# Reordering the vector engine's gated-product and projection-residual work around the token split, with the tensor engine's waits on the gated product divided to match

A Trainium2 kernel in raw Bass, reviewed for correctness before it was run.

## The reference

~~~python
import numpy as np
import jax
import jax.numpy as jnp
def _softmax(x, axis=-1):
    return jax.nn.softmax(x, axis=axis)
def _gelu(x):
    return jax.nn.gelu(x, approximate=True)
def _silu(x):
    return jax.nn.silu(x)
def _sigmoid(x):
    return jax.nn.sigmoid(x)
def _layernorm(x, axis=-1, eps=1e-05):
    m = jnp.mean(x, axis=axis, keepdims=True)
    v = jnp.var(x, axis=axis, keepdims=True)
    return (x - m) / jnp.sqrt(v + eps)
def _scatter_add(tgt, idx, src, axis=0):
    return tgt.at[idx].add(src)
def _segment_sum(src, seg, n):
    return jax.ops.segment_sum(src, seg, n)
kernel_name = 'mk_recurrent_d1_jaxref_r8_319757'
def setup_inputs(seed: int=0):
    np.random.seed(seed)
    _w = jnp.asarray
    def _L0_attn_setup():
        import jax, jax.numpy as jnp
        import numpy as np
        D_MODEL = 128
        N_SCALES = 2
        R_MIN, R_MAX = (0.9, 0.999)
        TH_MIN, TH_MAX = (0.01, 1.0)
        B, S, D_IN = (4, 512, 128)
        D_PER = D_MODEL // N_SCALES
        def _scan_op(q_i, q_j):
            a_i, b_i = q_i
            a_j, b_j = q_j
            return (a_i * a_j, a_j * b_i + b_j)
        key = jax.random.key(seed)
        ks = jax.random.split(key, 16)
        scale = 1.0 / np.sqrt(D_IN)
        inp = {'x': jax.random.normal(ks[0], (B, S, D_IN), jnp.float32)}
        k = 1
        for i in range(N_SCALES):
            inp[f'W_re{i}'] = jax.random.normal(ks[k], (D_IN, D_PER), jnp.float32) * scale
            k += 1
            inp[f'b_re{i}'] = jnp.zeros((D_PER,), jnp.float32)
            inp[f'W_im{i}'] = jax.random.normal(ks[k], (D_IN, D_PER), jnp.float32) * scale
            k += 1
            inp[f'b_im{i}'] = jnp.zeros((D_PER,), jnp.float32)
        inp['W_gate'] = jax.random.normal(ks[k], (D_MODEL, D_MODEL), jnp.float32) * (1.0 / np.sqrt(D_MODEL))
        inp['b_gate'] = jnp.zeros((D_MODEL,), jnp.float32)
        return inp
    _L0_attn_in = _L0_attn_setup()
    def _L0_ffn_setup():
        import jax, jax.numpy as jnp
        import numpy as np
        B, T, D = (1, 128, 128)
        E, S, H = (8, 2, 512)
        key = jax.random.key(seed)
        kx, kg, k1, k2, k3 = jax.random.split(key, 5)
        X = jax.random.normal(kx, (B, T, D), jnp.float32)
        Wg = jax.random.normal(kg, (D, E), jnp.float32) * 0.02
        bg = jnp.zeros((E,), jnp.float32)
        W1 = jax.random.normal(k1, (E, D, H), jnp.float32) * 0.02
        W3 = jax.random.normal(k3, (E, D, H), jnp.float32) * 0.02
        W2 = jax.random.normal(k2, (E, H, D), jnp.float32) * 0.02
        return {'X': X, 'Wg': Wg, 'bg': bg, 'W1': W1, 'W2': W2, 'W3': W3}
    _L0_ffn_in = _L0_ffn_setup()
    _d = {'L0_attn_x': _L0_attn_in['x'], 'L0_attn_W_re0': _L0_attn_in['W_re0'], 'L0_attn_b_re0': _L0_attn_in['b_re0'], 'L0_attn_W_im0': _L0_attn_in['W_im0'], 'L0_attn_b_im0': _L0_attn_in['b_im0'], 'L0_attn_W_re1': _L0_attn_in['W_re1'], 'L0_attn_b_re1': _L0_attn_in['b_re1'], 'L0_attn_W_im1': _L0_attn_in['W_im1'], 'L0_attn_b_im1': _L0_attn_in['b_im1'], 'L0_attn_W_gate': _L0_attn_in['W_gate'], 'L0_attn_b_gate': _L0_attn_in['b_gate'], 'L0_ffn_Wg': _L0_ffn_in['Wg'], 'L0_ffn_bg': _L0_ffn_in['bg'], 'L0_ffn_W1': _L0_ffn_in['W1'], 'L0_ffn_W2': _L0_ffn_in['W2'], 'L0_ffn_W3': _L0_ffn_in['W3']}
    _x0 = _d['L0_attn_x']
    _d['L0_attn_x'] = jax.random.normal(jax.random.fold_in(jax.random.key(seed), 1), (16, 256, 128), dtype=_x0.dtype)
    del _x0
    return _d
def reference(L0_attn_x, L0_attn_W_re0, L0_attn_b_re0, L0_attn_W_im0, L0_attn_b_im0, L0_attn_W_re1, L0_attn_b_re1, L0_attn_W_im1, L0_attn_b_im1, L0_attn_W_gate, L0_attn_b_gate, L0_ffn_Wg, L0_ffn_bg, L0_ffn_W1, L0_ffn_W2, L0_ffn_W3):
    def _L0_attn_ref(x, W_re0, b_re0, W_im0, b_im0, W_re1, b_re1, W_im1, b_im1, W_gate, b_gate):
        import jax, jax.numpy as jnp
        import numpy as np
        D_MODEL = 128
        N_SCALES = 2
        R_MIN, R_MAX = (0.9, 0.999)
        TH_MIN, TH_MAX = (0.01, 1.0)
        B, S, D_IN = (4, 512, 128)
        D_PER = D_MODEL // N_SCALES
        def _scan_op(q_i, q_j):
            a_i, b_i = q_i
            a_j, b_j = q_j
            return (a_i * a_j, a_j * b_i + b_j)
        r_vals = np.linspace(R_MAX, R_MIN, N_SCALES)
        th_vals = np.linspace(TH_MIN, TH_MAX, N_SCALES)
        Ws = [(W_re0, b_re0, W_im0, b_im0), (W_re1, b_re1, W_im1, b_im1)]
        h_scales = []
        for i in range(N_SCALES):
            r = float(r_vals[i])
            theta = float(th_vals[i])
            a_c = np.complex64(r * np.exp(1j * theta))
            W_re, b_re, W_im, b_im = Ws[i]
            b = (x @ W_re + b_re + 1j * (x @ W_im + b_im)).astype(jnp.complex64) * (1.0 - r)
            a = jnp.full(b.shape, a_c, dtype=jnp.complex64)
            _, h = jax.lax.associative_scan(_scan_op, (a, b), axis=1)
            h_scales.append(h.real)
        h = jnp.concatenate(h_scales, axis=-1)
        gate = jax.nn.sigmoid(h @ W_gate + b_gate)
        return gate * h
    def _L0_ffn_ref(X, Wg, bg, W1, W2, W3):
        import jax, jax.numpy as jnp
        import numpy as np
        B, T, D = (1, 128, 128)
        E, S, H = (8, 2, 512)
        logits = jnp.einsum('btd,de->bte', X, Wg) + bg
        topv, topi = jax.lax.top_k(logits, S)
        w = jax.nn.softmax(topv, axis=-1)
        xs = X[:, :, None, :] * w[..., None]
        out = X
        for e in range(E):
            h = jax.nn.silu(jnp.einsum('btsd,dh->btsh', xs, W1[e])) * jnp.einsum('btsd,dh->btsh', xs, W3[e])
            y = jnp.einsum('btsh,hd->btsd', h, W2[e])
            mask = (topi == e)[..., None]
            out = out + jnp.where(mask, y, 0.0).sum(axis=2)
        return out
    x = L0_attn_x
    xn = _layernorm(x, axis=-1)
    s = _L0_attn_ref(xn, L0_attn_W_re0, L0_attn_b_re0, L0_attn_W_im0, L0_attn_b_im0, L0_attn_W_re1, L0_attn_b_re1, L0_attn_W_im1, L0_attn_b_im1, L0_attn_W_gate, L0_attn_b_gate)
    g = _silu(_L0_ffn_ref(xn, L0_ffn_Wg, L0_ffn_bg, L0_ffn_W1, L0_ffn_W2, L0_ffn_W3))
    x = x + s * g
    return x
_drawn_inputs = setup_inputs
def setup_inputs(seed=0):
    import zlib
    import numpy as np
    out = dict(_drawn_inputs(seed))
    spreads = {'L0_attn_b_re0': (0.0, 0.8),
     'L0_attn_b_im0': (0.0, 0.8),
     'L0_attn_b_re1': (0.0, 0.8),
     'L0_attn_b_im1': (0.0, 0.8),
     'L0_attn_b_gate': (0.0, 0.8),
     'L0_ffn_bg': (0.0, 0.8)}
    factors = {'L0_attn_W_re0': 8.0,
     'L0_attn_W_im0': 8.0,
     'L0_attn_W_gate': 8.0,
     'L0_ffn_Wg': 8.0,
     'L0_ffn_W1': 8.0,
     'L0_ffn_W2': 8.0,
     'L0_ffn_W3': 8.0}
    for name, (base, spread) in spreads.items():
        noise = np.random.default_rng([zlib.crc32(name.encode()), seed]).standard_normal(out[name].shape)
        drawn = base * np.exp(spread * noise) if base else spread * noise
        out[name] = jnp.asarray(drawn.astype(out[name].dtype))
    for name, factor in factors.items():
        out[name] = (out[name] * factor).astype(out[name].dtype)
    return out
~~~

## The kernel before

This version passed the check below.

Parts that the change does not touch are left out, as marked.

~~~python
from contextlib import ExitStack
import numpy as np
import concourse.bass as bass
import concourse.mybir as mybir
F32 = mybir.dt.float32
F32R = mybir.dt.float32r
BF16 = mybir.dt.bfloat16
I32 = mybir.dt.int32
U32 = mybir.dt.uint32
ALU = mybir.AluOpType
ACT = mybir.ActivationFunctionType
X = mybir.AxisListType.X
P = 128
B, S, D = 16, 256, 128
TOK = B * S
NT = TOK // P
E, K, HID = 8, 2, 512
NC = HID // P
SC = 2
DP = D // SC
UW = 2 * SC * DP
GT = 8
NG = NT // GT
GB = GT // 2
HT4 = GT // 2
ROW = D + 1
REG = TOK + P
IDLE = E * REG
J = K * TOK // P + E
TURN = 8
TURNS = J // TURN
CT = 4
CHUNKS = NT // CT
PART = NT // (TURNS - 1)
EC = 3 * NC
EW = EC * P
DUMP = K * TOK
EPS = 1e-5
LOWEST = -3.0e38
R_VALS = np.linspace(0.999, 0.9, SC)
TH_VALS = np.linspace(0.01, 1.0, SC)
# ... lines 42 to 53 left out
def build(nc, x, w_re0, b_re0, w_im0, b_im0, w_re1, b_re1, w_im1, b_im1, w_gate, b_gate,
          w_g, b_g, w1, w2, w3, mix, mix_sums, out):
    rows_dram = nc.dram_tensor("rows_dram", (IDLE + P, ROW), F32).ap()
    y_dram = nc.dram_tensor("y_dram", (K * TOK, D), F32).ap()
    xn_dram = nc.dram_tensor("xn_dram", (TOK, D), F32).ap()
# ... lines 59 to 63 left out
    with ctx:
        def keep(name, shape, dt):
            return ctx.enter_context(nc.sbuf_tensor(name, shape, dt))
        def sem(name):
            return ctx.enter_context(nc.semaphore(name))
# ... lines 69 to 72 left out
        banks = [ctx.enter_context(nc.psum_tensor(f"bank{i}", [P, 512], F32)) for i in range(8)]
# ... lines 74 to 78 left out
def dispatch(nc, sem, banks, ident, ew, gated, plan, rows_dram, xn_tiles, x_tiles,
             w_proj, b_proj, w_gate, b_gate, w_g, b_g, w1, w2, w3, mix, mix_sums):
    ctx = ExitStack()
    with ctx:
        def sb(name, shape, dt):
            return ctx.enter_context(nc.sbuf_tensor(name, shape, dt))
        PW = UW + E
# ... lines 86 to 155 left out
        PAIRS = (2, 3, 0, 1)
# ... lines 157 to 175 left out
        gate_ready, tanh_done = sem("gate_ready"), sem("tanh_done")
        tanh_ready, gated_done = sem("tanh_ready"), sem("gated_done")
        route, wg_split = sem("route"), sem("wg_split")
        gap_done, exp_done, weight_done = sem("gap_done"), sem("exp_done"), sem("weight_done")
# ... lines 180 to 186 left out
        FIRST = 2
        N_CONSTS = 8
# ... lines 189 to 292 left out
        def _(act):
# ... lines 294 to 309 left out
                        act.wait_ge(split_lo, 4)
                    act.activation(tanh_t[:, 2 * q + half], gate_bank[half][:], ACT.Tanh, scale=0.5, bias=gbias[:]
                                   ).then_inc(tanh_done, 1)
            def tokens_hi(q):
                for half in range(2):
                    act.wait_ge(xt_ready, q * 2 + half + 1)
                    act.activation(xt_hi[:, half], xt_bank[half][:], ACT.Copy).then_inc(xt_hi_done, 1)
            def h_out(q, tb):
                act.wait_ge(h_ready, q * 2 + tb + 1)
                if q and tb == 0:
                    act.wait_ge(gated_done, q * 2)
                act.activation(h[:].rearrange("p (b t) d -> p t b d", t=2)[:, tb],
                               h_bank[tb][:].rearrange("p (b d) -> p b d", b=GB), ACT.Copy
                               ).then_inc(h_done, 1)
            def h_hi(q):
                for half in range(2):
                    act.wait_ge(ht_ready, q * 2 + half + 1)
                    act.activation(ht_hi[:, half], ht_bank[half][:], ACT.Copy).then_inc(ht_hi_done, 1)
            def projection_hi(q, first, end):
                for n in range(first, end):
                    act.wait_ge(u_ready, q * (GT // 2) + n + 1)
                    p = PAIRS[n]
                    act.activation(u_hi[:, 2 * p:2 * p + 2], u_bank[p][:].rearrange("p (i d) -> p i d", i=2),
                                   ACT.Copy).then_inc(u_hi_done, 1)
            def weighted_rows(q, first, end):
                for n in range(first, end):
                    i, slot = n // K, n % K
                    act.activation(rows[:, q % 2, slot * GT + i, 0:D], xn[:, q % 2, i], ACT.Copy,
                                   scale=weight[:, slot, i:i + 1]).then_inc(row_done, 1)
            def setup():
                act.wait_ge(consts_in, 16 * N_CONSTS)
                act.activation(gate_hi[:], gate_raw, ACT.Copy).then_inc(split_hi, 1)
                act.wait_ge(made, 1)
                act.activation(ident_r[:], ident[:], ACT.Copy).then_inc(split_hi, 1)
                act.wait_ge(mix_in, 16)
                act.activation(mix_hi[:], mix_raw, ACT.Copy).then_inc(mix_hi_done, 1)
                act.wait_ge(hb_ready, 1)
                act.activation(h_bias_hi[:].rearrange("p t d -> p (t d)"), h_bank[0][:, 0:2 * D], ACT.Copy
                               ).then_inc(hb_hi_done, 1)
            for q in range(NG):
                tokens_hi(q)
                if q == 0:
                    setup()
                else:
                    weighted_rows(q - 1, 6 if q > 1 else 4, K * GT)
                weights_hi(2 * q)
                weights_hi(2 * q + 1)
                if q:
                    h_out(q - 1, 0)
                else:
                    projection_hi(0, 0, 2)
                act.wait_ge(gap_done, q + 1)
                act.activation(ratio[:], gap[:], ACT.Exp).then_inc(exp_done, 1)
                if q:
                    h_out(q - 1, 1)
                    h_hi(q - 1)
                else:
                    projection_hi(0, 2, GT // 2)
                act.wait_ge(weight_done, q * 2 + 2)
                if q > 1:
                    act.wait_ge(groups_sent, q - 1)
                weighted_rows(q, 0, 4)
                if q:
                    projection_hi(q, 0, 2)
                    weighted_rows(q, 4, 6)
                    gate_tanh(q - 1)
                    projection_hi(q, 2, GT // 2)
            weighted_rows(NG - 1, 6, K * GT)
            for tb in range(2):
                h_out(NG - 1, tb)
            h_hi(NG - 1)
            gate_tanh(NG - 1)
        @block.vector
        def _(dve):
            def statistics(q, first, end):
                if first == 0:
                    dve.wait_ge(x_in[q % 2], q // 2 * 16 + 16)
                for i in range(first, end):
                    dve.bn_stats(stats[:, i], x_in_sb[:, q % 2, i]).then_inc(stats_done, 1)
            def next_statistics(q, i):
                if q + 1 < NG:
                    statistics(q + 1, i, i + 1)
            def deviation(q):
                dve.wait_ge(stats_done, q * GT + GT)
                dve.sem_inc(stats_seen, 1)
                for i in range(GT):
                    dve.bn_aggr(moments[:, i], stats[:, i]).then_inc(moments_done, 1)
            def variance(q):
                dve.wait_ge(moments_done, q * GT + GT)
                dve.tensor_scalar(var_eps[:], moments[:, :, 1], EPS, None, ALU.add).then_inc(var_done, 1)
            def projection_lo(q, n):
                dve.wait_ge(u_hi_done, q * (GT // 2) + n + 1)
                p = PAIRS[n]
                dve.tensor_tensor(u_lo[:, 2 * p:2 * p + 2], u_bank[p][:].rearrange("p (i d) -> p i d", i=2),
                                  u_hi[:, 2 * p:2 * p + 2].bitcast(F32), ALU.subtract).then_inc(u_lo_done, 1)
            def weights_lo(e):
                if e < FIRST:
                    return
                dve.wait_ge(w_hi_done, e + 1)
                dve.tensor_tensor(ew[:, e * EC:(e + 1) * EC, 1], ew_raw[:, e % 2].rearrange("p (c d) -> p c d", c=EC),
                                  ew[:, e * EC:(e + 1) * EC, 0].bitcast(F32), ALU.subtract
                                  ).then_inc(w_lo_done, 1)
            def h_lo(q, half):
                dve.wait_ge(ht_hi_done, q * 2 + half + 1)
                dve.tensor_tensor(ht_lo[:, half], ht_bank[half][:], ht_hi[:, half].bitcast(F32),
                                  ALU.subtract).then_inc(ht_lo_done, 1)
            def gated_half(q, half):
                dve.wait_ge(tanh_ready, q * 2 + half + 1)
                dve.scalar_tensor_tensor(
                    out=gated[:, q * GT + half * HT4:q * GT + (half + 1) * HT4, :].rearrange("p i d -> p (i d)"),
                    in0=gate_bank[half][:], scalar=1.0,
                    in1=h[:, half * HT4:(half + 1) * HT4].rearrange("p i d -> p (i d)"),
                    op0=ALU.add, op1=ALU.mult).then_inc(gated_done, 1)
            chained = [0]
            def chain(ins):
                ins.then_inc(route, 1)
                chained[0] += 1
            def chain_wait():
                dve.wait_ge(route, chained[0])
            statistics(0, 0, GT)
            deviation(0)
            variance(0)
            for q in range(NG):
                k = q % 2
                dve.wait_ge(rstd_done, q + 1)
                if q > 1:
                    dve.wait_ge(xn_out[k], q // 2 * 16)
                    dve.wait_ge(row_done, (q - 1) * K * GT)
                for i in range(GT):
                    dve.tensor_scalar(xn[:, k, i], x_in_sb[:, k, i], moments[:, i, 0:1], rstd[:, i:i + 1],
                                      ALU.subtract, ALU.mult).then_inc(xn_done, 1)
                if q == 0:
                    dve.wait_ge(split_hi, 2)
                    dve.tensor_tensor(route_hi_lo[:, E:2 * E], proj_raw[:, UW:PW],
                                      route_hi_lo[:, 0:E].bitcast(F32), ALU.subtract).then_inc(split_lo, 1)
                    dve.tensor_tensor(proj_lo[:], proj_raw[:, 0:UW], proj_hi[:].bitcast(F32), ALU.subtract
                                      ).then_inc(split_lo, 1)
                else:
                    if q > 1:
                        gated_half(q - 2, 0)
                        gated_half(q - 2, 1)
                    projection_lo(q - 1, 2)
                    projection_lo(q - 1, 3)
                for half in range(2):
                    dve.wait_ge(xt_hi_done, q * 2 + half + 1)
                    dve.tensor_tensor(xt_lo[:, half], xt_bank[half][:], xt_hi[:, half].bitcast(F32),
                                      ALU.subtract).then_inc(xt_lo_done, 1)
                if q == 0:
                    dve.wait_ge(consts_in, 16 * N_CONSTS)
                    dve.tensor_scalar(gbias[:], gbias_raw, 0.5, None, ALU.mult).then_inc(split_lo, 1)
                    dve.wait_ge(split_hi, 3)
                    dve.tensor_tensor(gate_lo[:], gate_raw, gate_hi[:].bitcast(F32), ALU.subtract
                                      ).then_inc(split_lo, 1)
                    dve.wait_ge(mix_hi_done, 1)
                    dve.tensor_tensor(mix_lo[:], mix_raw, mix_hi[:].bitcast(F32), ALU.subtract
                                      ).then_inc(mix_lo_done, 1)
                    dve.wait_ge(hb_hi_done, 1)
                    dve.tensor_tensor(h_bias_lo[:].rearrange("p t d -> p (t d)"), h_bank[0][:, 0:2 * D],
                                      h_bias_hi[:].rearrange("p t d -> p (t d)").bitcast(F32), ALU.subtract
                                      ).then_inc(hb_lo_done, 1)
                    dve.wait_ge(made, 8)
                dve.wait_ge(logits_ready, q + 1)
                parts = logits_at.rearrange("p (i s e) -> p s i e", s=2, e=E)
                dve.tensor_tensor(logits[:], parts[:, 0], g_bias[:].unsqueeze(1).broadcast_to([P, GT, E]), ALU.add
                                  ).then_inc(logits_done, 1)
                if q + 1 < NG:
                    statistics(q + 1, 0, 1)
                dve.wait_ge(logits_done, q * 2 + 1)
                dve.tensor_tensor(logits[:], parts[:, 1], logits[:], ALU.add).then_inc(logits_done, 1)
                dve.wait_ge(logits_done, q * 2 + 2)
                for s, l in enumerate((logits, logits2)):
                    chain(dve.tensor_reduce(best[:, s], l[:], X, ALU.max))
                    next_statistics(q, 1 + 4 * s)
                    chain_wait()
                    if s:
                        if q:
                            dve.wait_ge(exp_done, q)
                        dve.tensor_tensor(gap[:], best[:, 1], best[:, 0], ALU.subtract).then_inc(gap_done, 1)
                    chain(dve.tensor_tensor(key[:, 0], l[:], best[:, s].unsqueeze(2).broadcast_to([P, GT, E]),
                                            ALU.is_equal))
                    next_statistics(q, 2 + 4 * s)
                    chain_wait()
                    chain(dve.tensor_tensor(key[:, 1], key[:, 0],
                                            first_key[:].unsqueeze(1).broadcast_to([P, GT, E]), ALU.mult))
                    next_statistics(q, 3 + 4 * s)
                    chain_wait()
                    chain(dve.tensor_reduce(best_key[:, s], key[:, 1], X, ALU.max))
                    if s == 0:
                        next_statistics(q, 4)
                    chain_wait()
                    chain(dve.tensor_tensor(chosen[:, s], key[:, 1],
                                            best_key[:, s].unsqueeze(2).broadcast_to([P, GT, E]), ALU.is_equal))
                    chain_wait()
                    if s == 0:
                        chain(dve.scalar_tensor_tensor(out=logits2[:], in0=chosen[:, 0], scalar=LOWEST,
                                                       in1=logits[:], op0=ALU.mult, op1=ALU.add))
                        weights_lo(2 * q)
                        chain_wait()
                if q + 1 < NG:
                    deviation(q + 1)
                    variance(q + 1)
                dve.wait_ge(exp_done, q + 1)
                chain(dve.tensor_scalar(denom[:], ratio[:], 1.0, None, ALU.add))
                chain(dve.tensor_tensor(mask[:, :, 1:GT + 1], chosen[:, 0].rearrange("p i e -> p e i"),
                                        chosen[:, 1].rearrange("p i e -> p e i"), ALU.add))
                chain_wait()
                if q:
                    dve.wait_ge(row_done, q * K * GT)
                dve.reciprocal(weight[:, 0], denom[:]).then_inc(weight_done, 1)
                dve.tensor_tensor_scan(prefix[:].rearrange("p e i -> p (e i)"),
                                       keep_sum[:].rearrange("p e i -> p (e i)"),
                                       mask[:].rearrange("p e i -> p (e i)"), 0.0, ALU.mult, ALU.add
                                       ).then_inc(prefix_done, 1)
                dve.wait_ge(weight_done, q * 2 + 1)
                dve.tensor_tensor(weight[:, 1], ratio[:], weight[:, 0], ALU.mult).then_inc(weight_done, 1)
                if q > 1:
                    dve.wait_ge(groups_sent, q - 1)
                chain(dve.tensor_copy(rows[:, k, :, D].bitcast(U32), dest[:]))
                dve.wait_ge(pos_ready, q + 1)
                chain(dve.tensor_tensor(position[:], pos_at.rearrange("p (e i) -> p e i", e=E),
                                        region[:].unsqueeze(2).broadcast_to([P, E, GT]), ALU.add))
                chain_wait()
                dve.tensor_scalar(dest[:], dest[:], float(GT), None, ALU.add).then_inc(dest_done, 1)
                chain(dve.tensor_tensor(picked[:], chosen[:],
                                        position[:].rearrange("p e i -> p i e").unsqueeze(1)
                                        .broadcast_to([P, K, GT, E]), ALU.mult))
                dve.tensor_copy(mask[:, :, 0], prefix[:, :, GT]).then_inc(counts_in, 1)
                chain_wait()
                with nc.allow_low_precision(reason="a whole number below 2^24, summed in float32"):
                    dve.tensor_reduce(slot_row[:, k], picked[:].rearrange("p s i e -> p (s i) e"), X, ALU.add
                                      ).then_inc(idx_done, 1)
                if q:
                    h_lo(q - 1, 0)
                    h_lo(q - 1, 1)
                projection_lo(q, 0)
                projection_lo(q, 1)
                if q + 1 < NG:
                    weights_lo(2 * q + 1)
                dve.wait_ge(counts_in, q + 1)
            for half in range(2):
                gated_half(NG - 2, half)
            for n in (2, 3):
                projection_lo(NG - 1, n)
            done = [0]
            def then(ins):
                ins.then_inc(planning, 1)
                done[0] += 1
                dve.wait_ge(planning, done[0])
            dve.wait_ge(count_ready, 1)
            then(dve.tensor_copy(count[:], pos_at[0:1, 0:E]))
            then(dve.tensor_scalar(padded[:], count[:], float(P - 1), None, ALU.add))
            then(dve.tensor_scalar(tiles_i[:], padded[:], 7, None, ALU.arith_shift_right))
            then(dve.tensor_copy(tiles_f[:], tiles_i[:]))
            then(dve.tensor_tensor_scan(tile_end[:], keep_sum[0:1, 0, 1:E + 1], tiles_f[:], 0.0,
                                        ALU.mult, ALU.add))
            then(dve.tensor_scalar(jump[:], tiles_f[:], float(-P), float(REG), ALU.mult, ALU.add))
            then(dve.tensor_tensor(passed, steps[:].unsqueeze(2).broadcast_to([1, J, E]),
                                   tile_end[:].unsqueeze(1).broadcast_to([1, J, E]), ALU.is_ge))
            then(dve.tensor_tensor(jumped, passed, jump[:].unsqueeze(1).broadcast_to([1, J, E]),
                                   ALU.mult))
            then(dve.tensor_reduce(plan_f[:, 0], jumped, X, ALU.add))
            then(dve.tensor_reduce(plan_f[:, 1], passed, X, ALU.add))
            then(dve.scalar_tensor_tensor(out=plan_g, in0=steps[:], scalar=float(P), in1=plan_f[:, 0],
                                          op0=ALU.mult, op1=ALU.add))
            dve.tensor_scalar(plan[:, 0:J], plan_g, float(IDLE), None, ALU.min).then_inc(planned, 1)
            dve.tensor_scalar(plan[:, J:2 * J], plan_f[:, 1], float(E - 1), float(2 * EW), ALU.min, ALU.mult
                              ).then_inc(planned, 1)
            dve.tensor_tensor(plan[:, 2 * J:], count[:], region[0:1, :], ALU.add).then_inc(planned, 1)
            weights_lo(E - 1)
            for half in range(2):
                h_lo(NG - 1, half)
            for half in range(2):
                gated_half(NG - 1, half)
        @block.tensor
        def _(pe):
            def product(to, lhs, rhs, first=True, last=True):
                (a_hi, a_lo), (b_hi, b_lo) = lhs, rhs
                pe.matmul(to, a_hi, b_hi, start=first, stop=False, skip_group_check=True)
                pe.matmul(to, a_hi, b_lo, start=False, stop=False, skip_group_check=True)
                return pe.matmul(to, a_lo, b_hi, start=False, stop=last, skip_group_check=True)
            def mixing(q, tb):
                to = h_bank[tb][:].rearrange("p (b d) -> p b d", b=GB)
                for n, b in enumerate((h_bias_hi, h_bias_lo)):
                    pe.matmul(to, ident_r[:], b[:, tb].unsqueeze(1).broadcast_to([P, GB, D]),
                              start=(n == 0), stop=False, skip_group_check=True)
                pe.wait_ge(u_lo_done, (q + 1) * (GT // 2))
                halves = [(0, 1), (1, 0)] if tb else [(0, 0)]
                for i in range(SC):
                    to = h_bank[tb][:].rearrange("p (b s c) -> p b s c", b=GB, s=SC)[:, :, i]
                    terms = [(src, blk, part) for src, blk in halves for part in range(2)]
                    for n, (src, blk, part) in enumerate(terms):
                        at = ((i * 2 + part) * 2 + blk) * P
                        col = (i * 2 + part) * DP
                        u = [t[:].rearrange("p (b t) c -> p t b c", t=2)[:, src, :, col:col + DP]
                             for t in (u_hi, u_lo)]
                        mm = product(to, (mix_hi[:, at:at + P], mix_lo[:, at:at + P]), u,
                                     False, n == len(terms) - 1)
                mm.then_inc(h_ready, 1)
            def tokens_t(q):
                for half in range(2):
                    pe.wait_ge(xn_done, q * GT + (half + 1) * HT4)
                    for i in range(HT4):
                        t = pe.transpose(xt_bank[half][:, i * P:(i + 1) * P], xn[:, q % 2, half * HT4 + i], ident[:])
                    t.then_inc(xt_ready, 1)
            def h_t(q):
                pe.wait_ge(h_done, q * 2 + 2)
                for half in range(2):
                    for i in range(HT4):
                        t = pe.transpose(ht_bank[half][:, i * P:(i + 1) * P], h[:, half * HT4 + i], ident[:])
                    t.then_inc(ht_ready, 1)
            def gate(q):
                if q + 1 < NG:
                    pe.wait_ge(idx_done, q + 2)
                else:
                    pe.wait_ge(planning, 1)
                for half in range(2):
                    pe.wait_ge(ht_lo_done, q * 2 + half + 1)
                    product(gate_bank[half][:], (gate_hi[:], gate_lo[:]), (ht_hi[:, half], ht_lo[:, half])
                            ).then_inc(gate_ready, 1)
            def tanh_back(q):
                for half in range(2):
                    pe.wait_ge(tanh_done, q * 2 + half + 1)
                    for i in range(HT4):
                        t = pe.transpose(gate_bank[half][:, i * P:(i + 1) * P], tanh_t[:, 2 * q + half, i * P:(i + 1) * P],
                                         ident[:])
                    t.then_inc(tanh_ready, 1)
            def projection(q, first, end):
                for n in range(first, end):
                    p = PAIRS[n]
                    for i in (2 * p, 2 * p + 1):
                        half, at = i // HT4, (i % HT4) * P
                        mm = product(u_bank[p][:, (i % 2) * UW:(i % 2 + 1) * UW],
                                     (xt_hi[:, half, at:at + P], xt_lo[:, half, at:at + P]),
                                     (proj_hi[:], proj_lo[:]))
                    mm.then_inc(u_ready, 1)
            def bias_of_h():
                pe.wait_ge(consts_in, 16 * N_CONSTS)
                for tb in range(2):
                    for i in range(SC):
                        mm = pe.matmul(h_bank[0][:, tb * D + i * DP:tb * D + (i + 1) * DP],
                                       sums[:, i * S + tb * P:i * S + (tb + 1) * P],
                                       pbias[:, i * DP:(i + 1) * DP], start=True, stop=True)
                mm.then_inc(hb_ready, 1)
                pe.wait_ge(split_lo, 2)
            pe.wait_ge(made, 1)
            for q in range(NG):
                tokens_t(q)
                if q == 0:
                    bias_of_h()
                if q:
                    pe.wait_ge(idx_done, q)
                if q > 1:
                    pe.wait_ge(gated_done, (q - 1) * 2)
                for i in range(GT):
                    half, at = i // HT4, (i % HT4) * P
                    pe.wait_ge(xt_lo_done, q * 2 + half + 1)
                    to = logits_at[:, 2 * i * E:2 * (i + 1) * E]
                    pe.matmul(to, xt_hi[:, half, at:at + P], route_hi_lo[:], start=True, stop=False,
                              skip_group_check=True)
                    mm = pe.matmul(to[:, 0:E], xt_lo[:, half, at:at + P], route_hi_lo[:, 0:E], start=False,
                                   stop=True, skip_group_check=True)
                mm.then_inc(logits_ready, 1)
                if q:
                    mixing(q - 1, 0)
                    mixing(q - 1, 1)
                else:
                    projection(q, 0, GT // 2)
                pe.wait_ge(prefix_done, q + 1)
                to = pos_at.rearrange("p (e i) -> p e i", e=E)
                pe.matmul(to, before[:], mask[:, :, 1:GT + 1], start=True, stop=False)
                pe.matmul(to, ones_bf[:], prefix[:, :, 0:GT], start=False, stop=True).then_inc(pos_ready, 1)
                if q:
                    h_t(q - 1)
                    projection(q, 0, 2)
                    gate(q - 1)
                    projection(q, 2, GT // 2)
                    tanh_back(q - 1)
                if q == 0:
                    pe.wait_ge(split_hi, 4)
                    pe.wait_ge(split_lo, 4)
                    pe.wait_ge(mix_lo_done, 1)
                    pe.wait_ge(hb_lo_done, 1)
            pe.wait_ge(counts_in, NG)
            pe.wait_ge(gated_done, (NG - 1) * 2)
            pe.wait_ge(idx_done, NG)
            pe.matmul(pos_at[:, 0:E], ones_bf[:], mask[:, :, 0], start=True, stop=True).then_inc(count_ready, 1)
            mixing(NG - 1, 0)
            mixing(NG - 1, 1)
            h_t(NG - 1)
            gate(NG - 1)
            tanh_back(NG - 1)
def experts(nc, sem, banks, ident, ew, gated, plan, rows_dram, y_dram, x_tiles, xn_tiles,
            y_tiles, out_tiles):
    ctx = ExitStack()
    with ctx:
        def sb(name, shape, dt):
            return ctx.enter_context(nc.sbuf_tensor(name, shape, dt))
        row = sb("row", [P, TURN, ROW], F32)
        xt_hi = sb("row_t_hi", [P, 2, P], F32R)
        xt_lo = sb("row_t_lo", [P, 2, P], F32R)
        silu = sb("silu_a", [P, 2, HID], F32)
        hid = sb("hid", [P, 2, HID], F32)
        ht_hi = sb("hid_t_hi", [P, 2, HID], F32R)
        ht_lo = sb("hid_t_lo", [P, 2, HID], F32R)
        y = sb("y", [P, TURN, D], F32)
        x_all = sb("x_all", [P, NT, D], F32)
        xn_all = sb("xn_all", [P, NT, D], F32)
        pair = sb("pair", [P, K, NT, D], F32)
        a_bank, c_bank, ht_bank = banks[0:2], banks[2:4], banks[4:6]
        xt_bank, y_bank = banks[6], banks[7]
        row_in = [sem(f"row_in{k}") for k in range(TURN)]
        y_out = [sem(f"y_out{k}") for k in range(TURN)]
        xt_ready, xt_hi_done, xt_lo_done = sem("e_xt_ready"), sem("e_xt_hi_done"), sem("e_xt_lo_done")
        a_ready, silu_done = sem("a_ready"), sem("silu_done")
        c_ready, hid_done = sem("c_ready"), sem("hid_done")
        ht_ready, ht_hi_done, ht_lo_done = sem("e_ht_ready"), sem("e_ht_hi_done"), sem("e_ht_lo_done")
        y_ready, y_done, y_seen = sem("y_ready"), sem("y_done"), sem("y_seen")
        tail_in, stored = sem("tail_in"), sem("stored")
        pair_in = [sem(f"pair_in{c}") for c in range(CHUNKS)]
        part_sum_done, sum_done, silu2_done = sem("part_sum_done"), sem("sum_done"), sem("silu2_done")
        prod_done, res_done = sem("prod_done"), sem("res_done")
        block = ctx.enter_context(nc.Block())
        def tiles(eng, turn, head=1):
            for g in range(head):
                turn(g)
            with eng.Fori(head, TURNS - 1) as g:
                turn(g)
            turn(TURNS - 1)
        def chunk_of(t, c):
            return t[:, c * CT:(c + 1) * CT, :].rearrange("p i d -> p (i d)")
        def has(j, back):
            return not isinstance(j, int) or 0 <= j - back < J
        def loaded(eng, first, count, most):
            return nc.values_load_multi_w_load_instructions(
                plan[0:1, bass.ds(first, count)], engines=[eng], min_val=0, max_val=most,
                skip_runtime_bounds_check_because="the plan is clamped to this range on the chip")[1]
        def load_pair(eng, c):
            eng.dma_start(pair[:, :, c * CT:(c + 1) * CT, :], y_tiles[:, :, c * CT:(c + 1) * CT, :]
                          ).then_inc(pair_in[c], 16)
        @block.sync
        def _(sp):
            def turn(g):
                starts = loaded(mybir.EngineType.SP, g * TURN, TURN, IDLE)
                for k in range(TURN):
                    if not isinstance(g, int) or g:
                        sp.wait_ge(y_out[k], g * 16)
                    sp.dma_start(row[:, k], rows_dram[bass.ds(starts[k], P), :]).then_inc(row_in[k], 16)
                    if k == TURN // 2 and (not isinstance(g, int) or g):
                        part = bass.ds(g * PART - PART, PART)
                        sp.dma_start(x_all[:, part, :], x_tiles[:, part, :]).then_inc(tail_in, 16)
                        sp.dma_start(xn_all[:, part, :], xn_tiles[:, part, :]).then_inc(tail_in, 16)
            tiles(sp, turn)
            for k in range(TURN):
                sp.wait_ge(y_out[k], 16 * TURNS)
            for c in range(0, CHUNKS, 2):
                load_pair(sp, c)
            for c in range(CHUNKS):
                sp.wait_ge(res_done, c + 1)
                sp.dma_start(out_tiles[:, c * CT:(c + 1) * CT, :], pair[:, 0, c * CT:(c + 1) * CT, :]
                             ).then_inc(stored, 16)
            sp.wait_ge(stored, 16 * CHUNKS)
        @block.gpsimd
        def _(pool):
            with pool.Fori(0, TURNS) as g:
                for k in range(TURN):
                    pool.wait_ge(y_done, g * TURN + k + 1)
                    pool.sem_inc(y_seen, 1)
                    pool.indirect_dma_start(
                        out=y_dram[:, :],
                        out_offset=bass.IndirectOffsetOnAxis(ap=row[:, k, D:ROW].bitcast(U32), axis=0),
                        in_=y[:, k], in_offset=None,
                        bounds_check=DUMP - 1, oob_is_err=False).then_inc(y_out[k], 16)
            pool.wait_ge(tail_in, 32 * (TURNS - 1))
            for c in range(CHUNKS):
                pool.wait_ge(pair_in[c], 16)
                pool.tensor_tensor(chunk_of(pair[:, 1], c), chunk_of(pair[:, 1], c), chunk_of(xn_all, c), ALU.add
                                   ).then_inc(part_sum_done, 1)
        @block.scalar
        def _(act):
            act.preload_act_table(ACT.Silu)
            act.sem_inc(a_ready, 1)
            act.sem_inc(ht_ready, 2)
            def row_hi(j):
                act.wait_ge(xt_ready, j + 2)
                b = (k_of[0] + 1) % 2
                act.activation(xt_hi[:, b], xt_bank[:, 0:P], ACT.Copy).then_inc(xt_hi_done, 1)
            def hidden_hi(j):
                act.wait_ge(ht_ready, j + 2)
                b = (k_of[0] - 1) % 2
                act.activation(ht_hi[:, b], ht_bank[b][:], ACT.Copy).then_inc(ht_hi_done, 1)
            k_of = [-1]
# ... lines 801 to 933 left out
_INS = ["L0_attn_x", "L0_attn_W_re0", "L0_attn_b_re0", "L0_attn_W_im0", "L0_attn_b_im0", "L0_attn_W_re1",
        "L0_attn_b_re1", "L0_attn_W_im1", "L0_attn_b_im1", "L0_attn_W_gate", "L0_attn_b_gate", "L0_ffn_Wg",
        "L0_ffn_bg", "L0_ffn_W1", "L0_ffn_W2", "L0_ffn_W3"]
def kernel(**inputs):
# ... lines 938 to 943 left out
    args = [nc.dram_tensor(name, a.shape, mybir.dt.from_np(a.dtype), kind="ExternalInput").ap()
            for name, a in arrays.items()]
    args.append(nc.dram_tensor("out", (B, S, D), F32, kind="ExternalOutput").ap())
# ... lines 947 to 950 left out
~~~

## The change

The change shortens the path from the transposed tokens to the routing logits. Before the token residual `xt_lo`, the vector engine now does only one projection residual and one gated half. The other projection residual and the other gated half follow it, while the tensor engine computes logits. Half 1 of the gated product goes first, so the logits wait for that half alone, and `mixing` takes over the wait for both halves.

~~~diff
--- before.py
+++ after.py
@@ -444,17 +444,19 @@
                                       route_hi_lo[:, 0:E].bitcast(F32), ALU.subtract).then_inc(split_lo, 1)
                     dve.tensor_tensor(proj_lo[:], proj_raw[:, 0:UW], proj_hi[:].bitcast(F32), ALU.subtract
                                       ).then_inc(split_lo, 1)
                 else:
+                    projection_lo(q - 1, 2)
                     if q > 1:
-                        gated_half(q - 2, 0)
                         gated_half(q - 2, 1)
-                    projection_lo(q - 1, 2)
-                    projection_lo(q - 1, 3)
                 for half in range(2):
                     dve.wait_ge(xt_hi_done, q * 2 + half + 1)
                     dve.tensor_tensor(xt_lo[:, half], xt_bank[half][:], xt_hi[:, half].bitcast(F32),
                                       ALU.subtract).then_inc(xt_lo_done, 1)
+                if q:
+                    projection_lo(q - 1, 3)
+                if q > 1:
+                    gated_half(q - 2, 0)
                 if q == 0:
                     dve.wait_ge(consts_in, 16 * N_CONSTS)
                     dve.tensor_scalar(gbias[:], gbias_raw, 0.5, None, ALU.mult).then_inc(split_lo, 1)
                     dve.wait_ge(split_hi, 3)
@@ -545,9 +547,9 @@
                 projection_lo(q, 1)
                 if q + 1 < NG:
                     weights_lo(2 * q + 1)
                 dve.wait_ge(counts_in, q + 1)
-            for half in range(2):
+            for half in (1, 0):
                 gated_half(NG - 2, half)
             for n in (2, 3):
                 projection_lo(NG - 1, n)
             done = [0]
@@ -591,8 +593,10 @@
                 to = h_bank[tb][:].rearrange("p (b d) -> p b d", b=GB)
                 for n, b in enumerate((h_bias_hi, h_bias_lo)):
                     pe.matmul(to, ident_r[:], b[:, tb].unsqueeze(1).broadcast_to([P, GB, D]),
                               start=(n == 0), stop=False, skip_group_check=True)
+                if q:
+                    pe.wait_ge(gated_done, q * 2)
                 pe.wait_ge(u_lo_done, (q + 1) * (GT // 2))
                 halves = [(0, 1), (1, 0)] if tb else [(0, 0)]
                 for i in range(SC):
                     to = h_bank[tb][:].rearrange("p (b s c) -> p b s c", b=GB, s=SC)[:, :, i]
@@ -658,9 +662,9 @@
                     bias_of_h()
                 if q:
                     pe.wait_ge(idx_done, q)
                 if q > 1:
-                    pe.wait_ge(gated_done, (q - 1) * 2)
+                    pe.wait_ge(gated_done, (q - 1) * 2 - 1)
                 for i in range(GT):
                     half, at = i // HT4, (i % HT4) * P
                     pe.wait_ge(xt_lo_done, q * 2 + half + 1)
                     to = logits_at[:, 2 * i * E:2 * (i + 1) * E]
~~~

## The check

The check is the build for the chip, then a run in the instruction-level simulator with its race detector on. The run must end, and the outputs must be finite and agree with the reference within bounds. The ways it can end:

A. it passes
B. a data race: two accesses to the same memory (SBUF, PSUM or DRAM) that nothing orders, a PSUM bank conflict among them
C. a semaphore race: a wait that different increments can meet, or an increment or clear that is not ordered with a wait and can change what the wait sees
D. deadlock or hang: instructions wait on each other for ever, whether the build finds the cycle, the simulator stops, or the run times out
E. NaN or inf turns up in an output or on the way
F. wrong values: finite, but they differ from the reference by more than the check allows
G. a read of memory that was never written or still holds another tile's data, or an access out of bounds
H. the build refuses the kernel: no space, an operand or instruction that the hardware rules do not allow, or a check of the builder such as low-precision accumulation
I. the chip stops the program with an error

## The review, before the run

NG = 4. The bank assignments are among the omitted lines, so they are inferred here from the waits of the version that passed.

**Counts and deadlock.**
- `gated_done` still rises by two per group, now half 1 and then half 0 in every group but the last, `NG - 1`, which keeps half 0 first.
- At q = 2 the logits wait for 1 and `mixing(1)` waits for 2. At q = 3 the values are 3 and 4. In the tail both `count` and `mixing(3)` wait for 6. The vector engine alone increments, in order, so no threshold can be met by the wrong half.
- `gated_half(q-2, 0)` needs only `tanh_ready`, which `tanh_back(q-2)` raised one trip earlier. It precedes the vector engine's wait on `logits_ready`, so there is no cycle.
- `projection_lo(q-1, 3)` needs `u_hi_done`, which ACT raises before `tokens_hi(q)`. `u_lo_done` keeps its order n = 0, 1, 2, 3.

**SBUF reuse.**
- `xt_lo(q)` is now written before `projection_lo(q-1, 3)`, whose wait used to show that projection n = 3 had finished reading half 0 of `xt_lo`. It is still ordered: ACT waits for `u_ready` in `projection_hi(q-1, 2, 4)`, then runs `tokens_hi(q)`, and the vector engine waits for `xt_hi_done`. Safe.
- `h` is read by the late gated half. ACT's `h_out` holds at `act.wait_ge(gated_done, q * 2)`. Safe.
- `u_lo` is complete before `mixing` reads it, by `pe.wait_ge(u_lo_done, ...)`. Safe.

**PSUM banks.**
- The four `u_bank` entries fill four banks.
- `gate_bank` cannot overlap them, since projections on either side of `gate` are still unread. It cannot overlap `xt_bank` either, since `tokens_t(q+1)` waits only for `xn_done`.
- `gate(NG - 1)` waits for `planning`, so `pos_at` lies in a gate bank. The `idx_done` wait before the logits suggests that logits and `pos_at` share one. The reduced wait `(q - 1) * 2 - 1` covers half 1, so that bank is `gate_bank[1]`, and the logits look properly guarded.
- `h_bank[0]` is not a `u_bank`: in trip 0 `projection(0, 0, GT // 2)` runs without waiting for `hb_lo_done`.
- It is not an `xt_bank`, because `bias_of_h` follows `tokens_t(0)` without waiting for those reads.
- It is not the logits bank, which `mixing` would overwrite unread.
- If `xt_bank` has two banks of its own, only `gate_bank[0]` remains for `h_bank[0]`. The new wait inside `mixing` points the same way: `mixing` touches no other resource that the gated product uses.

**The place that deserves least trust** is the position of that wait. `mixing(q, tb)` first issues two bias matmuls, the first with `start=(n == 0)`, over all 4 × 128 = 512 columns of `h_bank[tb]`. Only afterwards comes `if q: pe.wait_ge(gated_done, q * 2)`.

Take PE trip q = 2. The logits need `gated_done` ≥ 1 and `xt_lo_done` ≥ 6. `mixing(1, 0)` then writes its bias into `h_bank[0]` at once. Meanwhile the vector engine, after `xt_lo`, still has `projection_lo(1, 3)` to do before `gated_half(0, 0)` reads `gate_bank[0]`. Nothing orders that read before the bias write.

The old code was covered because the logits waited for both halves. If the banks are shared as inferred, this is an unordered PE write against a DVE read in one bank, the collision described in the Trainium skill's "PSUM — Partial Sum Buffer". The gate values would be overwritten as well. The tail is safe, because `count` waits for 6 first.

The alternative is that `xt_bank` overlays `u_bank[2:4]` and `h_bank` has banks of its own. Then the new wait is merely conservative and the change passes.

**Numerics, shapes and build.** No operand, dtype or shape changes, and the arithmetic is the same.

Chances: A 29%, B 63%, C 1%, D 2%, E 1%, F 3%, G 1%, H 0%, I 0%.

Forecast: B

## The result

The version failed with a data race.

~~~text
PsumBankConflict: PSUM bank conflict (core 0): PE WRITE(bank4) and the earlier DVE READ(bank4) both use PSUM bank 4, partitions 0-31, and nothing orders them: the earlier instruction is DVE instruction #151 and engine PE is only synchronized with DVE instructions through #149. Two engines may not access one 2048-byte PSUM bank within the same 32-partition quadrant at the same time, reads included and whether or not their bytes overlap (here partitions 0-127 on DVE and 0-127 on PE): the bank is one single-ported RAM per partition and the hardware does not arbitrate. On trn2 the NEFF runs to completion and NRT reports TRAINIUM_NC_ERROR_TYPE_PSUM_COLLISION (NRT_EXEC_COMPLETED_WITH_ERR, code 1004), a colliding read can return corrupted data and a colliding Activation or DVE write is mostly dropped; measured for every pairing of a PE write, an Activation read or write and a DVE read or write in one block, clean across quadrants and across banks. Order the two with a semaphore wait, or put them on different banks. (neuron-cc's scheduler fences such pairs, in a pass concourse does not run; Tile serializes the accesses to each PSUM bank.)
Prior Instruction I-927 : DVE TensorScalarPtr wait:S[tanh_ready]>=1 out=[dt.float32@gated_set:[[4096, 128], [1, 512]]] in=[dt.float32@bank4_set:[[512, 128], [1, 512]], 1, dt.float32@h_set:[[1024, 128], [1, 512]]] op0=AluOpType.add reverse0=False op1=AluOpType.mult reverse1=False apply_transpose=False is_tensor_scalar_addr=False is_scalar_tensor_tensor=True is_tensor_tensor_scan=False negate_second_output=False  update:S[gated_done]++1
Current Instruction I-1378 :  PE Matmult out=[dt.float32@bank4_set:[[512, 128], [1, 512]]] in=[dt.float32r@h_bias_hi_set:[[256, 128], [0, 4], [1, 128]], dt.float32r@ident_r_set:[[128, 128], [1, 128]]] start_tensor_calc=True stop_tensor_calc=False tile_size=(128, 128) tile_position=(0, 0) 
~~~

## The repair

A later version passed the same check. Against the failing version:

~~~diff
--- before.py
+++ after.py
@@ -584,24 +584,24 @@
                 gated_half(NG - 1, half)
         @block.tensor
         def _(pe):
             def product(to, lhs, rhs, first=True, last=True):
                 (a_hi, a_lo), (b_hi, b_lo) = lhs, rhs
                 pe.matmul(to, a_hi, b_hi, start=first, stop=False, skip_group_check=True)
                 pe.matmul(to, a_hi, b_lo, start=False, stop=False, skip_group_check=True)
                 return pe.matmul(to, a_lo, b_hi, start=False, stop=last, skip_group_check=True)
             def mixing(q, tb):
+                if q:
+                    pe.wait_ge(gated_done, q * 2)
                 to = h_bank[tb][:].rearrange("p (b d) -> p b d", b=GB)
                 for n, b in enumerate((h_bias_hi, h_bias_lo)):
                     pe.matmul(to, ident_r[:], b[:, tb].unsqueeze(1).broadcast_to([P, GB, D]),
                               start=(n == 0), stop=False, skip_group_check=True)
-                if q:
-                    pe.wait_ge(gated_done, q * 2)
                 pe.wait_ge(u_lo_done, (q + 1) * (GT // 2))
                 halves = [(0, 1), (1, 0)] if tb else [(0, 0)]
                 for i in range(SC):
                     to = h_bank[tb][:].rearrange("p (b s c) -> p b s c", b=GB, s=SC)[:, :, i]
                     terms = [(src, blk, part) for src, blk in halves for part in range(2)]
                     for n, (src, blk, part) in enumerate(terms):
                         at = ((i * 2 + part) * 2 + blk) * P
                         col = (i * 2 + part) * DP
                         u = [t[:].rearrange("p (b t) c -> p t b c", t=2)[:, src, :, col:col + DP]
~~~

## Which parts matter

Each of these was run through the same check:

- only the part of the repair at lines 593 to 593 (from `to = h_bank[tb][:].rearrange("p (b d) -> p b d", b=GB)`) of the failing version: passed the check
- only the part of the repair at lines 597 to 598 (from `if q:`) of the failing version: failed with a data race, as before

## Why

**The two instructions.** The reader is `I-927`. It waits for `S[tanh_ready]>=1`, reads `bank4` and `h_set`, writes `gated_set` and increments `gated_done`, so it is a `gated_half` call. That function waits for `tanh_ready` at `q * 2 + half + 1`. The value 1 means q = 0 and half = 0, so `gate_bank[0]` is bank 4. In the vector loop this call is `gated_half(q - 2, 0)` at q = 2.

The writer is `I-1378`. It multiplies `h_bias_hi` with `ident_r`, with `start_tensor_calc=True`, into all 512 columns of bank 4. That is the first bias matmul of a `mixing` call.

The candidates narrow to one:
- `mixing(0, ...)` comes before `gate(0)` and `tanh_back(0)`, so it is ordered before the read.
- `mixing(1, 1)` and every later call follow the wait for `gated_done` ≥ 2 that stands inside `mixing(1, 0)`.
- That leaves `mixing(1, 0)` in tensor trip q = 2, so `h_bank[0]` is bank 4 as well.

**Why nothing orders them.** In trip q = 2 the tensor engine passes `pe.wait_ge(gated_done, (q - 1) * 2 - 1)`, which is 1. That covers half 1 only, because the vector engine now does half 1 first. The logits then wait for `xt_lo_done` up to 6, which is the second `xt_lo` write of that trip.

After this write the vector engine still has `projection_lo(q - 1, 3)` and then `gated_half(q - 2, 0)` to do. On the tensor side, `mixing(1, 0)` issues its two bias matmuls at once. Its `pe.wait_ge(gated_done, q * 2)` stands below them.

The message says the tensor engine is synchronized through #149 and the reader is #151. A count of the vector block's printed instructions, leaving out waits and `sem_inc`, puts `xt_lo` half 1 of trip q = 2 at 149, `projection_lo(1, 3)` at 150 and `gated_half(0, 0)` at 151.

Before the change the logits waited for `(q - 1) * 2`, that is for both halves, so the bias matmuls were covered. The change lowered that wait. It put the missing half of the protection behind the first write to the shared bank.

The same order of lines leaves `mixing(2, 0)` exposed in trip q = 3: the logits wait for 3 and the late wait is for 4. No run shows that one, since the check stopped at the first. `mixing(3, 0)` in the tail is covered by `pe.wait_ge(gated_done, (NG - 1) * 2)`.

**The repair.** The lines that count are the two inserted at the top of `mixing`: `if q:` and `pe.wait_ge(gated_done, q * 2)`. For q = 1 they hold the bias matmul until `gated_done` is 2. The second increment comes from `gated_half(0, 0)`, the reading instruction itself. This is a real ordering of the read before the write, so it cures the race.

The runs of parts agree. The insertion alone passed. Removing the later wait alone failed with the same kind of race. With the wait at the top, the lower copy is already met when it is reached, so deleting it is tidying.

**Not settled.** No run shows what values would have come out. The repaired version passed with the reduced logits wait and the new vector order, so those did not need to be undone. Which bank holds the logits is not printed.

## On a chip

Yes, it can do harm. The Trainium skill's page "PSUM — Partial Sum Buffer" and the tool message both say that a TensorE write meeting a VectorE read in one bank and quadrant raises PSUM_COLLISION (status 1004), and that the read can return wrong data. By the code, a bias matmul that lands before the read would also replace the gate values in bank 4; nothing shown tells how often the two would meet in time on a chip.

## The review in hindsight

The review forecast B and named the right lines. The step that decided it was asking where the moved wait stands: "`mixing(q, tb)` first issues two bias matmuls", and "Only afterwards comes `if q: pe.wait_ge(gated_done, q * 2)`". It then gave the trip, q = 2, the thresholds 1 and 6, and the reader, `gated_half(0, 0)` on `gate_bank[0]`. The tool message shows the reader, and its #149 fits the trip and the thresholds.

The bank layout was not printed. The review inferred that `h_bank[0]` shares a bank with `gate_bank[0]` from the waits of the version that passed, and the message confirms it as bank 4. Its remaining doubt, that `h_bank` might have banks of its own, could not be closed from the lines printed.

The one gap is small. The review worked out trip q = 2 and declared the tail safe. It listed 3 and 4 for trip q = 3 under its counts, but did not say that this trip has the same exposure.

## What to carry to other kernels

When one wait is lowered and the rest of its protection moves to a later wait, list every write to the shared bank between the two positions. The new wait must stand before the first of them, and an opening matmul such as a bias counts as a write even when the main products come later. PSUM accesses collide per bank and quadrant and the hardware does not arbitrate, so check accesses by VectorE and ScalarE against TensorE writes, and against each other, bank by bank.
